# A change to a kernel

A Trainium2 kernel in raw Bass. Each change is traced through the code before it is run; then its result is given, and at the end why.

## The inputs

From the reference program:

~~~python
kernel_name = 'mk_recurrent_d1_jaxref_r8_578c39'
_drawn_inputs = setup_inputs
def setup_inputs(seed: int=0):
    np.random.seed(seed)
    _w = jnp.asarray
    def _L0_attn_setup():
        import jax, jax.numpy as jnp
        import numpy as np
        EMB = 512
        HEADS = 32
        SCALE = 4
        D = EMB // HEADS
        HKV = HEADS // SCALE
        B, S = (2, 256)
        key = jax.random.key(seed)
        ks = jax.random.split(key, 7)
        std = 0.02
        return {'x': jax.random.normal(ks[0], (B, S, EMB), jnp.float32), 'Wq': jax.random.normal(ks[1], (EMB, D, HEADS), jnp.float32) * std, 'bq': jnp.zeros((D, HEADS), jnp.float32), 'Wk': jax.random.normal(ks[2], (EMB, D, HKV), jnp.float32) * std, 'bk': jnp.zeros((D, HKV), jnp.float32), 'Wv': jax.random.normal(ks[3], (EMB, D, HKV), jnp.float32) * std, 'bv': jnp.zeros((D, HKV), jnp.float32)}
    _L0_attn_in = _L0_attn_setup()
    def _L0_ffn_setup():
        import jax, jax.numpy as jnp
        import numpy as np
        RMS_EPS = 1e-05
        key = jax.random.key(seed)
        k1, k2, k3, k4 = jax.random.split(key, 4)
        B, S, H, I = (1, 256, 512, 1792)
        x = jax.random.normal(k1, (B, S, H), dtype=jnp.float32)
        ln_w = jnp.ones((H,), dtype=jnp.float32)
        gate_w = jax.random.normal(k2, (I, H), dtype=jnp.float32) * 0.02
        up_w = jax.random.normal(k3, (I, H), dtype=jnp.float32) * 0.02
        down_w = jax.random.normal(k4, (H, I), dtype=jnp.float32) * 0.02
        return {'x': x, 'ln_w': ln_w, 'gate_w': gate_w, 'up_w': up_w, 'down_w': down_w}
    _L0_ffn_in = _L0_ffn_setup()
    _d = {'L0_attn_x': _L0_attn_in['x'], 'L0_attn_Wq': _L0_attn_in['Wq'], 'L0_attn_bq': _L0_attn_in['bq'], 'L0_attn_Wk': _L0_attn_in['Wk'], 'L0_attn_bk': _L0_attn_in['bk'], 'L0_attn_Wv': _L0_attn_in['Wv'], 'L0_attn_bv': _L0_attn_in['bv'], 'L0_ffn_ln_w': _L0_ffn_in['ln_w'], 'L0_ffn_gate_w': _L0_ffn_in['gate_w'], 'L0_ffn_up_w': _L0_ffn_in['up_w'], 'L0_ffn_down_w': _L0_ffn_in['down_w']}
    _x0 = _d['L0_attn_x']
    _d['L0_attn_x'] = jax.random.normal(jax.random.fold_in(jax.random.key(seed), 1), (1, 2048, 512), dtype=_x0.dtype)
    del _x0
    return _d
def setup_inputs(seed=0):
    import zlib
    import numpy as np
    out = dict(_drawn_inputs(seed))
    spreads = {'L0_attn_bq': (0.0, 0.8),
     'L0_attn_bk': (0.0, 0.8),
     'L0_attn_bv': (0.0, 0.8),
     'L0_ffn_ln_w': (1.0, 0.6)}
    factors = {'L0_attn_Wq': 8.0,
     'L0_attn_Wk': 8.0,
     'L0_attn_Wv': 6.936,
     'L0_ffn_gate_w': 7.871,
     'L0_ffn_up_w': 6.824,
     'L0_ffn_down_w': 6.811}
    for name, (base, spread) in spreads.items():
        noise = np.random.default_rng([zlib.crc32(name.encode()), seed]).standard_normal(out[name].shape)
        drawn = base * np.exp(spread * noise) if base else spread * noise
        out[name] = jnp.asarray(drawn.astype(out[name].dtype))
    for name, factor in factors.items():
        out[name] = (out[name] * factor).astype(out[name].dtype)
    return out
~~~

## The kernel

This version passes the check below. Parts that the changes do not touch are left out, as marked.

~~~python
from contextlib import ExitStack
import concourse.bass as bass
from concourse import mybir
F32 = mybir.dt.float32
F32R = mybir.dt.float32r
ALU = mybir.AluOpType
ACT = mybir.ActivationFunctionType
X = mybir.AxisListType.X
P = 128
EPS = 1e-5
D = 16
HKV = 8
REP = 4
QKV = 3 * D * HKV
DG = D * HKV
HALF = D // 2
WA11, WA12, WA22, WS1, WS2, WS3, WS4 = range(7)
WA21 = WS1
ZB11, ZB21, ZB12, ZB22, ZT1, ZT2, ZT3 = range(7)
ZT4 = ZB12
M1, M2, M3, M4 = (WA11, ZB11), (WA12, ZB21), (WS4, ZB22), (WA22, ZT4)
M5, M6, M7 = (WS1, ZT1), (WS2, ZT2), (WS3, ZT3)
def build(nc, x, wq, bq, wk, bk, wv, bv, lnw, gate_up, down, out):
    T, E = x.shape
    K = E // P
    TB = 512
    J = TB // P
    NI = gate_up.shape[0]
    PAIRS = T // (2 * TB)
    GROUPS = PAIRS * NI
    ITEMS = 2 * GROUPS
    JJ = 2 * J
# ... lines 33 to 35 left out
    GATE_BANK, UP_BANK = 1, 2
    LAST = GROUPS - 1
# ... lines 38 to 40 left out
    w_kept = nc.dram_tensor("w_kept", [NI, P, 14 * 256], F32).ap()
    wd_kept = nc.dram_tensor("wd_kept", [NI, P, 2 * E], F32).ap()
    with ExitStack() as ctx:
# ... lines 44 to 50 left out
        w_ops = sb("w_ops", [P, 2, 2, 7, 256], F32R)
        wd_ops = sb("wd_ops", [P, 3, 2, E], F32R)
        h_hi, h_lo = sb("h_hi", [P, 2, TB], F32R), sb("h_lo", [P, 2, TB], F32R)
        h_kept = sb("h_kept", [P, NI, TB])
        wqkv_hi, wqkv_lo = sb("wqkv_hi", [P, K, QKV], F32R), sb("wqkv_lo", [P, K, QKV], F32R)
        raw = sb("raw", [P, 8 * TB])
        xz = sb("xz", [P, JJ, E])
# ... lines 58 to 61 left out
        scores = sb("scores", [P, 4, D * D])
# ... lines 63 to 65 left out
        lnw_sb = sb("lnw_sb", [P, K])
# ... lines 67 to 76 left out
        gu_raw = raw[:, 0:4 * TB].rearrange("p (s c n) -> p s c n", s=2, n=P)
        w_sum = raw[:, 4 * TB:6 * TB].rearrange("p (m n) -> p m n", n=256)
        wd_raw = raw[:, 6 * TB:8 * TB].rearrange("p (s n) -> p s n", s=2)
        zT = (h_kept[:, NI - 8:NI, :].rearrange("p a b -> p (a b)").rearrange("p (k t) -> p k t", k=K),
              raw[:].rearrange("p (k t) -> p k t", k=K))
        wq_raw = h_kept[:, 0:J, :]
        wqkv_raw = qkv[:, SLOTS - K:SLOTS, :]
        bq_raw = h_kept[:, J, :]
        raw_tiles = raw[:].rearrange("p (j n) -> p j n", n=E)
        fin_x = (xz[:, J:JJ, :], raw_tiles[:, 0:J, :], raw_tiles[:, J:JJ, :], xz[:, J:JJ, :])
        fin_y = xz[:, 0:J, :]
        gu_ps = ps("gu_ps", [P, 4, TB])
        y_ps = ps("y_ps", [P, J, E])
# ... lines 90 to 93 left out
        def bank_c(g):
            return 1 + g % 2
        def qkv_bank(index):
            return 3 * (1 - index % 2)
        def z_bank(j):
            return (0, 1, 3, 2)[j % 4]
        x_in = [sem(f"x_in{j}") for j in range(JJ)]
        gate_in, up_in = [sem(f"gate_in{s}") for s in range(2)], [sem(f"up_in{s}") for s in range(2)]
        wd_in = [sem(f"wd_in{s}") for s in range(2)]
        lnw_in, wkv_in, bias_in = sem("lnw_in"), sem("wkv_in"), sem("bias_in")
        wq_in = [sem(f"wq_in{a}") for a in range(2)]
        w_stored, w_loaded = [sem(f"w_stored{s}") for s in range(2)], [sem(f"w_loaded{s}") for s in range(2)]
# ... lines 106 to 108 left out
        m1_done, m2_done, m3_done, m4_done = sem("m1_done"), sem("m2_done"), sem("m3_done"), sem("m4_done")
        m6_done, m7_done, gate1_done = sem("m6_done"), sem("m7_done"), sem("gate1_done")
# ... lines 111 to 116 left out
        z_hi_done, z_raw_done, t_hi_done = sem("z_hi_done"), sem("z_raw_done"), sem("t_hi_done")
        wqkv_hi_done, exp_done, y_done, table_loaded = sem("wqkv_hi_done"), sem("exp_done"), sem("y_done"), sem("table_loaded")
        c22_done, c12_done, h0_done, h1_done = sem("c22_done"), sem("c12_done"), sem("h0_done"), sem("h1_done")
        w_summed, w_lo_a, w_lo_s = sem("w_summed"), sem("w_lo_a"), sem("w_lo_s")
        bn_done, stats_done, var_done, z_done = sem("bn_done"), sem("stats_done"), sem("var_done"), sem("z_done")
        z_lo_done, t_added, t_lo_done = sem("z_lo_done"), sem("t_added"), sem("t_lo_done")
        wqkv_lo_done, bias_summed, qkv_out = sem("wqkv_lo_done"), sem("bias_summed"), sem("qkv_out")
        attn_step, gated_done, fin_done = sem("attn_step"), sem("gated_done"), sem("fin_done")
# ... lines 125 to 127 left out
        def wait(eng, s, value):
            if value > 0:
                eng.wait_ge(s, value)
# ... lines 131 to 137 left out
        def item_of(pair, blk, n):
            return next(u for u in range(2 * NI * pair, 2 * NI * (pair + 1)) if item(u) == (blk, n))
        def a_pieces(n):
            return n + 2
# ... lines 142 to 150 stand in the diff
                return h_hi[:, u % 2, :], h_lo[:, u % 2, :]
            m, c = divmod(u - FREE, 2)
            return z_hi[:, m, c, :], z_lo[:, m, c, :]
        LATE = ITEMS - 7
        w_late = w_ops[:].rearrange("p a s m n -> p (a s m n)").rearrange("p (u s n) -> p u s n", u=7, s=2)
# ... lines 156 to 159 left out
        def y_ready(pair, blk, j):
            if pair == PAIRS - 1 and blk == 1:
                return J * (ITEMS - 2) + 2 * (j + 1)
            return J * item_of(pair, blk, NI - 1) + j + 1
# ... lines 164 to 172 left out
        def scores_end(pair):
            return places.index((False, 2 * pair + 1, 5)) + 1
        def values_end(tile):
# ... lines 176 to 188 stand in the diff
        def exps_in(g):
            return [p for p in range(JJ) if attn_before(g - 1) < scores_end(p) <= attn_before(g)] if g else []
        def first_reduce(g):
            before = attn_before(g) + shares[g][0]
            return next((q for q in range(before, before + shares[g][1]) if places[q][2] in (1, 3)), 0)
        block = ctx.enter_context(nc.Block())
        @block.sync
        def _(sp):
            def load_x(pair, tiles):
                for j in tiles:
                    if pair:
                        sp.wait_ge(transposed, JJ)
                    sp.dma_start(xz[:, j, :], x_tiles[JJ * pair + j]).then_inc(x_in[j], 16)
            def load_gate(n):
                s = n % 2
# ... lines 204 to 222 stand in the diff
                on_chip, kept = operands(n, n % 2)
                sp.dma_start(kept, on_chip).then_inc(w_stored[n % 2], 16)
            def keep_wd(n):
                sp.wait_ge(wd_lo_done, n + 1)
                sp.dma_start(wd_kept[n], wd_ops[:, n % 3].rearrange("p s n -> p (s n)").bitcast(F32))\
# ... lines 228 to 234 stand in the diff
            def load_wd(u):
                n = item(u)[1]
                if u < NI + 3:
                    sp.wait_ge(wd_stored[u % 3], 16 * ((u - 3) // 3 + 1))
                    sp.wait_ge(wd_stored[n % 3], 16 * (n // 3 + 1))
                sp.wait_ge(d_done, J * (u - 2))
                sp.dma_start(wd_place(u).rearrange("p s n -> p (s n)").bitcast(F32), wd_kept[n]).then_inc(wd_loaded[u % 3], 16)
            def load_late_wd(u):
                sp.wait_ge(m3_done, GROUPS)
                sp.dma_start(wd_place(u).rearrange("p s n -> p (s n)").bitcast(F32), wd_kept[item(u)[1]])\
                  .then_inc(wd_late_loaded[u - LATE], 16)
            def load_fin_x(f):
                if f == 0:
                    sp.wait_ge(transposed, 2 * JJ)
                elif f < 3:
                    sp.wait_ge(t_lo_done, 8)
                else:
                    sp.wait_ge(fin_stored, 16 * J)
                sp.dma_start(fin_x[f], x_blocks[f]).then_inc(fin_x_in[f], 16)
            def store(f, tiles=range(J)):
                for j in tiles:
                    sp.wait_ge(fin_done, J * f + j + 1)
                    sp.dma_start(out_tiles[J * f + j], fin_x[f][:, j, :]).then_inc(fin_stored, 16)
            load_x(0, range(0, J))
            sp.dma_start(lnw_sb[:], lnw).then_inc(lnw_in, 16)
            load_gate(0)
            for a in (0, 2):
                sp.dma_start(wq_raw[:, a:a + 2, :], wq.rearrange("(k p) n -> p k n", p=P)[:, a:a + 2, :])\
                  .then_inc(wq_in[a // 2], 16)
            load_up(0)
            sp.dma_start(wqkv_raw[:, :, DG:2 * DG], wk.rearrange("(k p) n -> p k n", p=P)).then_inc(wkv_in, 16)
            sp.dma_start(wqkv_raw[:, :, 2 * DG:], wv.rearrange("(k p) n -> p k n", p=P)).then_inc(wkv_in, 16)
            load_x(0, (J,))
            sp.dma_start(bq_raw, bq.partition_broadcast(P)).then_inc(bias_in, 16)
            sp.dma_start(bias[:, DG:2 * DG], bk.partition_broadcast(P)).then_inc(bias_in, 16)
            sp.dma_start(bias[:, 2 * DG:], bv.partition_broadcast(P)).then_inc(bias_in, 16)
            load_x(0, range(J + 1, JJ))
            load_gate(1)
            load_up(1)
# ... lines 274 to 293 stand in the diff
                load_wd(u)
                if u == 2 * NI - 4:
                    load_fin_x(0)
            for g in range(NI, GROUPS):
                load_wd(g + NI)
                if NI < g < LAST:
                    load_w(g + 1)
# ... lines 301 to 314 left out
            sp.wait_ge(fin_stored, 16 * J * 4)
        @block.gpsimd
        def _(pool):
# ... lines 318 to 339 left out
            def h_lo_part(u):
# ... lines 341 to 343 left out
                if u < FREE:
                    wait(pool, d_done, J * (u - 1))
                src = h_kept[:, n, :] if blk else h0[:, n % 2, :]
                pool.tensor_tensor(lo, src, hi.bitcast(F32), ALU.subtract).then_inc(h_lo_done, 1)
            def wd_lo_part(n):
                pool.wait_ge(wd_hi_done, n + 1)
                wait(pool, attn_step, first_reduce(n))
# ... lines 351 to 389 left out
        def _(pe):
            def product(acc, g, m, start=False):
                wi, zi = m
                for c in range(2):
                    w_h, w_l = (w_ops[:, g % 2, s, wi, c * P:(c + 1) * P] for s in range(2))
                    pe.matmul(acc, w_h, z_hi[:, zi, c, :], start=start and c == 0, stop=False,
                              skip_group_check=True)
                    pe.matmul(acc, w_h, z_lo[:, zi, c, :], start=False, stop=False, skip_group_check=True)
                    end = pe.matmul(acc, w_l, z_hi[:, zi, c, :], start=False, stop=c == 1,
# ... lines 399 to 408 stand in the diff
                        w_h, w_l = (w_ops[:, g % 2, s, wi, c * P:(c + 1) * P] for s in range(2))
                        first, last = (wi, zi, c) == (*operands[0], 0), (wi, zi, c) == (*operands[1], 1)
                        pe.matmul(acc, w_h, z_hi[:, zi, c, :], start=first, stop=False)
# ... lines 412 to 423 stand in the diff
                pe.wait_ge(w_hi_a, 1)
                pe.wait_ge(z_hi_done, J)
                for n, (wi, zi, c) in enumerate(chunks):
                    pe.matmul(acc, w_ops[:, 0, 0, wi, c * P:(c + 1) * P], z_hi[:, zi, c, :], start=n == 0, stop=False)
                pe.wait_ge(w_lo_a, 1)
                for wi, zi, c in chunks:
                    pe.matmul(acc, w_ops[:, 0, 1, wi, c * P:(c + 1) * P], z_hi[:, zi, c, :], start=False, stop=False)
                pe.wait_ge(z_lo_done, J)
                for n, (wi, zi, c) in enumerate(chunks):
                    end = pe.matmul(acc, w_ops[:, 0, 0, wi, c * P:(c + 1) * P], z_lo[:, zi, c, :], start=False,
                                    stop=n == 3)
                end.then_inc(m2_done, 1)
            def first_up0():
                acc = gu_ps[:, UP_BANK, :]
                chunks = [(wi, zi, c) for wi, zi in ((WA21, ZB11), (WA22, ZB21)) for c in range(2)]
                pe.wait_ge(w_hi_a, 2)
                for n, (wi, zi, c) in enumerate(chunks):
                    w_h = w_ops[:, 0, 0, wi, c * P:(c + 1) * P]
                    pe.matmul(acc, w_h, z_hi[:, zi, c, :], start=n == 0, stop=False)
                    pe.matmul(acc, w_h, z_lo[:, zi, c, :], start=False, stop=False)
                pe.wait_ge(w_lo_a, 2)
                for n, (wi, zi, c) in enumerate(chunks):
# ... lines 446 to 454 stand in the diff
                eight(gu_ps[:, GATE_BANK, :], g, ((WA11, ZB12), (WA12, ZB22))).then_inc(gate1_done, 1)
            def up1(g):
                pe.wait_ge(h0_done, g + 1)
                eight(gu_ps[:, UP_BANK, :], g, ((WA21, ZB12), (WA22, ZB22))).then_inc(m3_done, 1)
# ... lines 459 to 467 stand in the diff
            def m2(g):
# ... lines 469 to 475 stand in the diff
                    pe.wait_ge(h1_done, g)
                else:
                    pe.wait_ge(silu0_done, g)
                product(gu_ps[:, bank_c(g), :], g, M5, start=True)
            def m6(g):
                pe.wait_ge(t_lo_done, 4 * (g // NI) + 3)
                pe.wait_ge(seeded, sevens(g))
                product(gu_ps[:, bank_a(g), :], g, M6).then_inc(m6_done, 1)
            def m7(g):
                pe.wait_ge(u2_done, sevens(g))
                product(gu_ps[:, bank_a(g), :], g, M7).then_inc(m7_done, 1)
            def m4(g):
                pe.wait_ge(t_lo_done, 4 * (g // NI) + 4)
                pe.wait_ge(u3_done, sevens(g))
                product(gu_ps[:, bank_a(g), :], g, M4).then_inc(m4_done, 1)
            def m3(g):
                pe.wait_ge(c22_done, sevens(g))
                product(gu_ps[:, bank_c(g), :], g, M3).then_inc(m3_done, 1)
            def down_wait(u):
# ... lines 495 to 497 left out
                elif u >= LATE:
# ... lines 499 to 501 left out
            def down_tile(u, j):
                blk, n = item(u)
                if n == 0 and u:
                    if blk == 0 or u < 2 * NI:
                        pe.wait_ge(y_done, J * (u // NI - 1) + j + 1)
                    elif j == 1:
                        pe.wait_ge(silu0_done, GROUPS)
                    elif j == 2:
                        pe.wait_ge(c12_done, sevens(LAST))
                    else:
                        pe.wait_ge(h0_done, GROUPS - (j == 0))
                acc = gu_ps[:, j, :] if u >= 2 * NI and blk else y_ps[:, j, :]
                hi, lo = (part[:, j * P:(j + 1) * P] for part in h_place(u))
                wd = wd_place(u)
                pe.matmul(acc, hi, wd[:, 0, :], start=n == 0, stop=False)
                pe.matmul(acc, hi, wd[:, 1, :], start=False, stop=False)
                pe.matmul(acc, lo, wd[:, 0, :], start=False, stop=n == NI - 1).then_inc(d_done, 1)
            def down_product(u):
                down_wait(u)
                for j in range(J):
                    down_tile(u, j)
            def qkv_product(index):
                pair = index // JJ
                j = QKV_ORDER[pair][index % JJ]
                pe.wait_ge(z_lo_done, JJ * pair + j + 1)
                if pair:
                    pe.wait_ge(z_raw_done, 2 * JJ)
                wait(pe, qkv_out, index - 1)
                acc = gu_ps[:, qkv_bank(index), 0:QKV]
                zi, t = 2 * (j // J), slice((j % J) * P, (j % J + 1) * P)
                z_h = [z_hi[:, zi + k // 2, k % 2, t] for k in range(K)]
                z_l = [z_lo[:, zi + k // 2, k % 2, t] for k in range(K)]
                pe.wait_ge(wqkv_hi_done, 2)
                for k in range(K):
                    pe.matmul(acc, z_h[k], wqkv_hi[:, k, :], start=k == 0, stop=False)
                    pe.matmul(acc, z_l[k], wqkv_hi[:, k, :], start=False, stop=False)
                pe.wait_ge(wqkv_lo_done, 2)
                for k in range(K):
                    end = pe.matmul(acc, z_h[k], wqkv_lo[:, k, :], start=False, stop=k == K - 1)
                end.then_inc(qkv_done, 1)
            def transpose_tile(acc, pair, j):
# ... lines 543 to 546 left out
                for k in range(K):
                    end = pe.transpose(acc[:, k * P:(k + 1) * P], xz[:, j, k * P:(k + 1) * P], ident[:])
                end.then_inc(transposed, 1)
            def second_tile(j):
                pe.wait_ge(z_raw_done, j - J + 1)
# ... lines 552 to 567 left out
            gate1(0)
            up1(0)
            for index in range(4, JJ):
                qkv_product(index)
            for g in range(1, NI):
# ... lines 573 to 577 left out
                down_product(g - 1)
                m4(g)
                m3(g)
            def next_tile(j):
                if j < 3:
                    pe.wait_ge(h0_done, NI)
                elif j == 3:
                    pe.wait_ge(c12_done, sevens(NI - 1))
                else:
                    pe.wait_ge(z_raw_done, JJ + j - 3)
                transpose_tile(gu_ps[:, z_bank(j), :], 1, j)
            for j in range(J):
                next_tile(j)
            down_product(NI - 1)
            next_tile(4)
            down_product(NI)
            next_tile(5)
            next_tile(6)
            down_product(NI + 1)
            next_tile(7)
            for u in range(NI + 2, 2 * NI - 1):
# ... lines 599 to 610 stand in the diff
                m2(g)
                m7(g)
                down_product(g + NI - 1)
                m4(g)
                m3(g)
            for u in range(ITEMS - NI - 1, ITEMS - 2):
                down_product(u)
# ... lines 618 to 623 left out
        def _(act):
            def scale(n):
# ... lines 626 to 628 left out
                for k in range(K):
                    a, b = k, K + (k + 2) % K
                    w = gu_raw[:, s, a:b + 1:b - a, :]
                    end = act.activation(w, w, ACT.Copy, scale=lnw_sb[:, k:k + 1])
                end.then_inc(gu_scaled, 1)
            def first_hi(part):
                act.wait_ge((gate_in, up_in)[part][0], 16)
                for m, c, k in first_places(part):
                    end = act.activation(w_ops[:, 0, 0, m, c * P:(c + 1) * P], gu_raw[:, 0, 2 * m + c, :], ACT.Copy,
                                         scale=lnw_sb[:, k:k + 1])
# ... lines 639 to 645 stand in the diff
                               ACT.Copy).then_inc(w_hi_a, 1)
            def hi_s(n):
                act.wait_ge(w_summed, 4 * n)
                act.activation(w_ops[:, n % 2, 0, WS1:WS4 + 1, :].rearrange("p m n -> p (m n)"),
                               w_sum[:].rearrange("p m n -> p (m n)"), ACT.Copy).then_inc(w_hi_s, 1)
            def hi_wd(n):
                act.wait_ge(wd_in[n % 2], 16 * (n // 2 + 1))
                wait(act, d_done, J * (n - 2))
                wait(act, wd_stored[n % 3], 16 * (n // 3))
                act.activation(wd_ops[:, n % 3, 0, :], wd_raw[:, n % 2, :], ACT.Copy).then_inc(wd_hi_done, 1)
            def z_acc(pair, j):
                return gu_ps[:, z_bank(j), :] if pair else y_ps[:, j % J, :]
# ... lines 658 to 662 left out
            def z_hi_tile(pair, j):
                act.wait_ge(transposed, JJ * pair + j + 1)
                zi, t = 2 * (j // J), slice((j % J) * P, (j % J + 1) * P)
                dst = z_hi[:, zi:zi + 2, :, t].rearrange("p m c t -> p (m c) t")
                act.activation(dst, z_acc(pair, j).rearrange("p (k t) -> p k t", k=K), ACT.Copy).then_inc(z_hi_done, 1)
# ... lines 668 to 674 stand in the diff
            def t_hi(pair, n):
                zi, k, b = ((ZT1, 0, 0), (ZT3, 0, 1), (ZT2, 2, 1), (ZT4, 2, 0))[n]
# ... lines 677 to 683 stand in the diff
                if plain(g - 1):
                    act.wait_ge(silu1_done, g)
                else:
                    act.wait_ge(c12_done, sevens(g - 1))
                act.activation(gu_ps[:, bank_b(g), :], gu_ps[:, bank_a(g), :], ACT.Copy).then_inc(seeded, 1)
            def silu0(g):
                act.wait_ge(m2_done, g + 1)
                if g >= 2:
                    act.wait_ge(h_lo_done, item_of((g - 2) // NI, 0, (g - 2) % NI) + 1)
                acc = gu_ps[:, GATE_BANK if plain(g) else bank_b(g), :]
                act.activation(h0[:, g % 2, :], acc, ACT.Silu).then_inc(silu0_done, 1)
            def take_u2(g):
                act.wait_ge(m6_done, sevens(g))
                act.wait_ge(h1_done, g)
                act.activation(u2[:], gu_ps[:, bank_a(g), :], ACT.Copy).then_inc(u2_done, 1)
            def take_u3(g):
                act.wait_ge(m7_done, sevens(g))
# ... lines 701 to 707 stand in the diff
                    act.wait_ge(c12_done, sevens(g))
                    act.activation(u2[:], u2[:], ACT.Silu).then_inc(silu1_done, 1)
            def h_hi_part(u):
                blk, n = item(u)
                g = NI * (u // (2 * NI)) + n
                act.wait_ge(h1_done if blk else h0_done, g + 1)
                if u < FREE:
                    wait(act, d_done, J * (u - 1))
                else:
                    act.wait_ge(m3_done, GROUPS)
                src = h_kept[:, n, :] if blk else h0[:, n % 2, :]
                act.activation(h_place(u)[0], src, ACT.Copy).then_inc(h_hi_done, 1)
# ... lines 720 to 724 left out
            def exps(pairs):
                for p in pairs:
                    act.wait_ge(attn_step, scores_end(p))
                    s = scores[:, 2 * (p % 2):2 * (p % 2) + 2, :].rearrange("p a n -> p (a n)")
                    act.activation(s, s, ACT.Exp, scale=float(D) ** -0.5).then_inc(exp_done, 1)
                if pairs:
                    load_silu()
            def y_out(f, j):
# ... lines 733 to 738 left out
                acc = gu_ps[:, j, :] if f == 3 else y_ps[:, j, :]
                act.activation(fin_y[:, j, :], acc, ACT.Silu).then_inc(y_done, 1)
# ... lines 741 to 748 left out
            for j in range(J):
                z_hi_tile(0, j)
            z_raw_tile(0, 0)
            z_raw_tile(0, 1)
# ... lines 753 to 755 left out
            z_raw_tile(0, 2)
            z_raw_tile(0, 3)
            silu0(0)
            z_tile(J)
            z_tile(J + 1)
            z_hi_tile(0, J)
            z_tile(J + 2)
            z_tile(J + 3)
            z_raw_tile(0, J)
            z_hi_tile(0, J + 1)
            z_hi_tile(0, J + 2)
            z_raw_tile(0, J + 1)
            z_hi_tile(0, J + 3)
            z_raw_tile(0, J + 2)
            z_raw_tile(0, J + 3)
            hi_wd(0)
            h_hi_part(0)
            scale(1)
            hi_a(1)
            t_hi(0, 0)
            silu1(0)
            t_hi(0, 1)
            t_hi(0, 2)
            hi_s(1)
            scale(2)
            for g in range(1, NI):
                if g >= 2:
                    silu1(g - 1)
# ... lines 784 to 800 stand in the diff
            silu1(NI - 1)
            for j in range(J):
                z_hi_tile(1, j)
            h_hi_part(NI)
            z_raw_tile(1, 0)
            for j in range(J):
                y_out(0, j)
            h_hi_part(NI + 1)
            z_raw_tile(1, 1)
            z_raw_tile(1, 2)
            z_hi_tile(1, 4)
            z_raw_tile(1, 3)
            h_hi_part(NI + 2)
            z_hi_tile(1, 5)
            z_raw_tile(1, 4)
            z_hi_tile(1, 6)
            z_raw_tile(1, 5)
            h_hi_part(NI + 3)
            z_raw_tile(1, 6)
            z_hi_tile(1, 7)
            z_raw_tile(1, 7)
            for u in range(NI + 4, 2 * NI):
# ... lines 823 to 838 stand in the diff
                silu0(g)
                take_u3(g)
                exps(exps_in(g))
                if g == LAST:
                    h_hi_part(2 * NI + NI - 1)
                h_hi_part(item_of(1, 0, g - NI))
            silu1(LAST)
            exps(exps_in(GROUPS))
            for u in range(FREE, ITEMS):
                h_hi_part(u)
# ... lines 849 to 851 left out
            exps([p for p in range(JJ) if scores_end(p) > attn_before(GROUPS)])
# ... lines 853 to 855 left out
        def _(dve):
# ... lines 857 to 888 left out
            def z_lo_tile(pair, j):
                bank = gu_ps[:, z_bank(j), :] if pair else y_ps[:, j % J, :]
                zi, t = 2 * (j // J), slice((j % J) * P, (j % J + 1) * P)
                dve.wait_ge(z_hi_done, JJ * pair + j + 1)
                dve.tensor_tensor(z_lo[:, zi:zi + 2, :, t].rearrange("p m c t -> p (m c) t"),
                                  bank.rearrange("p (k t) -> p k t", k=K),
                                  z_hi[:, zi:zi + 2, :, t].rearrange("p m c t -> p (m c) t").bitcast(F32),
                                  ALU.subtract).then_inc(z_lo_done, 1)
            def t_add(pair, n):
                z1, z2 = zT[pair][:, 0:2, :], zT[pair][:, 2:4, :]
                one, two = slice(0, TB), slice(TB, 2 * TB)
                if n == 0:
                    dve.wait_ge(z_raw_done, JJ * (pair + 1))
                    a, b, c = z1[:, :, one], z1[:, :, two], z1[:, :, one]
                elif n == 1:
                    a, b, c = z1[:, :, two], z2[:, :, two], z1[:, :, two]
                elif n == 2:
# ... lines 906 to 911 left out
            def t_lo(pair, n):
                zi, k, b = ((ZT1, 0, 0), (ZT3, 0, 1), (ZT2, 2, 1), (ZT4, 2, 0))[n]
                dve.wait_ge(t_hi_done, 4 * pair + n + 1)
                dve.tensor_tensor(z_lo[:, zi, :, :], zT[pair][:, k:k + 2, b * TB:(b + 1) * TB],
                                  z_hi[:, zi, :, :].bitcast(F32), ALU.subtract).then_inc(t_lo_done, 1)
            def sums(n):
                g = gu_raw[:, n % 2].rearrange("p (m c) n -> p m (c n)", c=2)
                a11, a12, a22, a21 = g[:, 0, :], g[:, 1, :], g[:, 2, :], g[:, 3, :]
                dve.wait_ge(gu_scaled, n)
                wait(dve, w_lo_s, n - 1)
                dve.tensor_tensor(w_sum[:, 0, :], a21, a22, ALU.add).then_inc(w_summed, 1)
                dve.tensor_tensor(w_sum[:, 2, :], a11, a21, ALU.subtract).then_inc(w_summed, 1)
                dve.wait_ge(w_summed, 4 * n - 3)
                dve.tensor_tensor(w_sum[:, 1, :], w_sum[:, 0, :], a11, ALU.subtract).then_inc(w_summed, 1)
                dve.wait_ge(w_summed, 4 * n - 1)
                dve.tensor_tensor(w_sum[:, 3, :], a12, w_sum[:, 1, :], ALU.subtract).then_inc(w_summed, 1)
            def first_lo(part):
                dve.wait_ge(w_hi_a, part + 1)
                for m, c, k in first_places(part):
                    t = slice(c * P, (c + 1) * P)
                    end = dve.scalar_tensor_tensor(w_ops[:, 0, 1, m, t], gu_raw[:, 0, 2 * m + c, :], lnw_sb[:, k:k + 1],
                                                   w_ops[:, 0, 0, m, t].bitcast(F32), ALU.mult, ALU.subtract)
                end.then_inc(w_lo_a, 1)
            def lo_a(n):
                dve.wait_ge(w_hi_a, a_pieces(n))
                dve.tensor_tensor(w_ops[:, n % 2, 1, WA11:WS1, :].rearrange("p m n -> p (m n)"),
                                  gu_raw[:, n % 2, 2 * WA11:2 * WS1, :].rearrange("p c n -> p (c n)"),
                                  w_ops[:, n % 2, 0, WA11:WS1, :].rearrange("p m n -> p (m n)").bitcast(F32),
                                  ALU.subtract).then_inc(w_lo_a, 1)
            def lo_s(n):
                dve.wait_ge(w_hi_s, n)
                dve.tensor_tensor(w_ops[:, n % 2, 1, WS1:WS4 + 1, :].rearrange("p m n -> p (m n)"),
                                  w_sum[:].rearrange("p m n -> p (m n)"),
                                  w_ops[:, n % 2, 0, WS1:WS4 + 1, :].rearrange("p m n -> p (m n)").bitcast(F32),
                                  ALU.subtract).then_inc(w_lo_s, 1)
            def qkv_take(index):
# ... lines 948 to 953 left out
                dve.scalar_tensor_tensor(qkv[:, tile % SLOTS, :], gu_ps[:, bank, 0:QKV], rms[:, tile:tile + 1], bias[:],
                                         ALU.mult, ALU.add).then_inc(qkv_out, 1)
            def c22(g):
                dve.wait_ge(u3_done, sevens(g))
                dve.tensor_tensor(u3[:], gu_ps[:, bank_c(g), :], u3[:], ALU.add).then_inc(c22_done, 1)
            def c12(g):
                dve.wait_ge(m3_done, g + 1)
                dve.wait_ge(u2_done, sevens(g))
                dve.tensor_tensor(u2[:], gu_ps[:, bank_c(g), :], u2[:], ALU.add).then_inc(c12_done, 1)
            def times_up0(g):
                dve.wait_ge(m4_done, g + 1)
                dve.wait_ge(silu0_done, g + 1)
                acc = gu_ps[:, UP_BANK if plain(g) else bank_a(g), :]
                dve.tensor_tensor(h0[:, g % 2, :], h0[:, g % 2, :], acc, ALU.mult).then_inc(h0_done, 1)
            def times_up1(g):
                dve.wait_ge(silu1_done, g + 1)
                if g >= NI:
                    dve.wait_ge(h_lo_done, item_of(0, 1, g - NI) + 1)
                if plain(g):
                    dve.wait_ge(m3_done, g + 1)
                    up = gu_ps[:, UP_BANK, :]
                else:
                    dve.wait_ge(c22_done, sevens(g))
                    up = u3[:]
                dve.tensor_tensor(h_kept[:, g % NI, :], u2[:], up, ALU.mult).then_inc(h1_done, 1)
            def attn_scores(tile, step):
                slot = 2 * (tile // 2 % 2) + tile % 2
# ... lines 981 to 985 left out
                if step == 0:
                    dve.wait_ge(qkv_out, qkv_index(tile) + 1)
# ... lines 988 to 995 left out
            def attn_values(tile, step):
                slot = 2 * (tile // 2 % 2) + tile % 2
# ... lines 998 to 1015 left out
            def attention(steps):
                for _ in range(min(steps, STEPS - taken[0])):
                    values, tile, step = places[taken[0]]
                    wait(dve, attn_step, taken[0])
                    (attn_values if values else attn_scores)(tile, step).then_inc(attn_step, 1)
                    taken[0] += 1
# ... lines 1022 to 1066 left out
            times_up0(0)
# ... lines 1068 to 1073 left out
            lo_a(1)
            sums(1)
            times_up1(0)
            qkv_take(4)
            t_lo(0, 0)
            qkv_take(5)
            t_lo(0, 1)
            lo_s(1)
            qkv_take(6)
            t_lo(0, 2)
            qkv_take(7)
            t_add(0, 3)
            for g in range(1, NI):
                if g > 1:
                    c12(g - 1)
# ... lines 1089 to 1097 stand in the diff
                    later_stats(range(0, J))
                if g == 9:
                    later_stats(range(J, JJ))
# ... lines 1101 to 1104 left out
                        normalise_tile(1, j)
                if g == 13:
                    for j in range(J, JJ):
# ... lines 1108 to 1115 stand in the diff
            c12(NI - 1)
            times_up1(NI - 1)
            for j in range(JJ):
# ... lines 1119 to 1121 left out
            for n, steps in enumerate(BURST_SHARES):
                attention(steps)
                if n < JJ:
# ... lines 1125 to 1139 stand in the diff
                if g - NI in FINISH_IN:
                    finish(1, FINISH_IN.index(g - NI))
                attention(shares[g][1])
                c22(g)
                attention(shares[g][2])
                times_up0(g)
                attention(shares[g][3])
            c12(LAST)
            times_up1(LAST)
            attention(6)
            for j in range(J):
                finish(2, j)
                attention(2)
            attention(STEPS)
            for j in range(J):
                finish(3, j)
def kernel(L0_attn_x, L0_attn_Wq, L0_attn_bq, L0_attn_Wk, L0_attn_bk, L0_attn_Wv, L0_attn_bv,
# ... lines 1157 to 1160 left out
    _, T, E = L0_attn_x.shape
    I = L0_ffn_gate_w.shape[0]
    def expand(w):
        return np.asarray(w).reshape(I // P, P, E // P, P).transpose(0, 3, 2, 1)
    arrays = {
        "x": np.asarray(L0_attn_x).reshape(T, E),
        "wq": np.asarray(L0_attn_Wq).reshape(E, -1),
        "bq": np.asarray(L0_attn_bq).reshape(-1),
        "wk": np.asarray(L0_attn_Wk).reshape(E, -1),
        "bk": np.asarray(L0_attn_bk).reshape(-1),
        "wv": np.asarray(L0_attn_Wv).transpose(0, 2, 1).reshape(E, -1),
        "bv": np.asarray(L0_attn_bv).T.reshape(-1),
        "lnw": np.asarray(L0_ffn_ln_w).reshape(E // P, P).T,
        "gate_up": np.concatenate([expand(L0_ffn_gate_w), np.roll(expand(L0_ffn_up_w), -2, 2)], 2)
                     .reshape(I // P, P, 2 * E),
        "down": np.asarray(L0_ffn_down_w).T.reshape(I // P, P, E),
# ... lines 1177 to 1181 left out
    out = nc.dram_tensor("out", (T, E), F32, kind="ExternalOutput").ap()
    build(nc, *args, out)
    r = run_bass_kernel_spmd(nc, [arrays], core_ids=[0])
    return np.asarray(r.results[0]["out"]).reshape(1, T, E)
~~~

## The check

Each version is built for the chip and then run in the instruction-level simulator with its race detector on. The run must end, and the outputs must be finite and agree with the reference within bounds. A version can fail by a data race, a semaphore race, a deadlock, NaN or inf, wrong values, a read of memory that it has not written, or a refusal by the build. The simulator fills memory that was never written with NaN and refuses most reads of bytes that still belong to an earlier tile.

## Change 1, to the kernel above

~~~diff
--- before.py
+++ after.py
@@ -142,9 +142,11 @@
         def first_places(part):
             return [(2 * part + c // 2, c % 2, (c + 2 * part) % K) for c in range(K)]
         def sevens(g):
-            return g - g // NI
+            return g
         def plain(g):
-            return g % NI == 0
+            return g == 0
+        def stores_before(n):
+            return max(0, n // 2 - (n % 2 == 0))
         FREE = ITEMS - NI + 1
         def h_place(u):
             if u < FREE:
@@ -176,13 +178,13 @@
             return places.index((True, tile, 6)) + 1
         PAIR_SHARES = (((0, 0, 0, 0), (0, 0, 0, 0), (0, 0, 1, 0), (1, 3, 2, 0), (1, 2, 1, 1), (0, 3, 1, 0),
                         (1, 3, 1, 0), (1, 4, 1, 0), (1, 0, 2, 1), (0, 2, 0, 0), (1, 1, 1, 1), (0, 3, 1, 0),
-                        (0, 1, 1, 1), (0, 2, 2, 1)),
-                       ((0, 0, 5, 0), (0, 5, 4, 0), (0, 5, 2, 0), (0, 4, 2, 0), (1, 6, 1, 1), (1, 6, 3, 0),
+                        (0, 1, 1, 1), (0, 0, 2, 0)),
+                       ((0, 2, 3, 0), (0, 5, 4, 0), (0, 5, 2, 0), (0, 4, 2, 0), (1, 6, 1, 1), (1, 6, 3, 0),
                         (1, 4, 2, 0), (1, 6, 1, 1), (0, 6, 3, 0), (1, 5, 2, 0), (1, 6, 3, 1), (0, 4, 3, 0),
                         (1, 5, 2, 0), (1, 6, 3, 1)))
         FINISH_IN = (3, 4, 6, 7)
         shares = PAIR_SHARES[0] + PAIR_SHARES[1]
-        BURST_SHARES = (2, 2, 2, 3, 4, 4, 5, 4, 3)
+        BURST_SHARES = (2, 3, 3, 4, 4, 4, 5, 4, 3)
         BURST = sum(BURST_SHARES)
         def attn_before(g):
             return min(STEPS, sum(sum(s) for s in shares[:g]) + (BURST if g >= NI else 0))
@@ -204,19 +206,17 @@
                 if n >= 2:
                     sp.wait_ge(w_lo_a, a_pieces(n - 2))
                     wait(sp, w_summed, 4 * (n - 2))
-                sp.dma_start(gu_raw[:, s, 0:K, :], gate_up[n, :, 0:E].rearrange("p (c n) -> p c n", n=P))\
+                sp.dma_start(gu_raw[:, s, 0:K, :], gate_up[n % NI, :, 0:E].rearrange("p (c n) -> p c n", n=P))\
                   .then_inc(gate_in[s], 16)
             def load_up(n):
                 s = n % 2
-                sp.dma_start(gu_raw[:, s, K:2 * K, :], gate_up[n, :, E:2 * E].rearrange("p (c n) -> p c n", n=P))\
+                sp.dma_start(gu_raw[:, s, K:2 * K, :], gate_up[n % NI, :, E:2 * E].rearrange("p (c n) -> p c n", n=P))\
                   .then_inc(up_in[s], 16)
             def load_down(n):
                 wait(sp, wd_lo_done, n - 1)
                 sp.dma_start(wd_raw[:, n % 2, :], down[n]).then_inc(wd_in[n % 2], 16)
             def operands(n, slot):
-                m = 4 if plain(n) else 7
-                return (w_ops[:, slot, :, 0:m, :].bitcast(F32),
-                        w_kept[n, :, 0:2 * m * 256].rearrange("p (s m n) -> p s m n", s=2, n=256))
+                return (w_ops[:, slot].bitcast(F32), w_kept[n].rearrange("p (s m n) -> p s m n", s=2, n=256))
             def keep_w(n):
                 sp.wait_ge(w_lo_a, a_pieces(n))
                 wait(sp, w_lo_s, n)
@@ -228,7 +228,7 @@
                   .then_inc(wd_stored[n % 3], 16)
             def load_w(g):
                 n, s = g % NI, g % 2
-                sp.wait_ge(w_stored[s], 16 * (NI // 2))
+                sp.wait_ge(w_stored[s], 16 * stores_before(NI + s))
                 sp.wait_ge(m3_done, g - 1)
                 on_chip, kept = operands(n, s)
                 sp.dma_start(on_chip, kept).then_inc(w_loaded[s], 16)
@@ -274,20 +274,19 @@
             load_down(0)
             load_down(1)
             for g in range(NI):
-                if g + 2 < NI:
+                if g + 2 <= NI:
                     load_gate(g + 2)
                     load_up(g + 2)
                 if g == 3:
                     load_x(1, range(JJ))
-                keep_w(g)
                 if g:
+                    keep_w(g)
                     keep_wd(g - 1)
                     if g + 1 < NI:
                         load_down(g + 1)
             load_wd(NI)
             load_wd(NI + 1)
             keep_wd(NI - 1)
-            load_w(NI)
             load_w(NI + 1)
             load_wd(NI + 2)
             for u in range(NI + 3, 2 * NI):
@@ -399,10 +398,10 @@
                                     skip_group_check=True)
                 return end
             def need_a(g):
-                if g < NI:
+                if g <= NI:
                     pe.wait_ge(w_lo_a, a_pieces(g))
                 else:
-                    pe.wait_ge(w_loaded[g % 2], 16 * ((g - NI) // 2 + 1))
+                    pe.wait_ge(w_loaded[g % 2], 16 * ((g - NI - 1) // 2 + 1))
             def eight(acc, g, operands):
                 for wi, zi in operands:
                     for c in range(2):
@@ -412,12 +411,6 @@
                         pe.matmul(acc, w_h, z_lo[:, zi, c, :], start=False, stop=False)
                         end = pe.matmul(acc, w_l, z_hi[:, zi, c, :], start=False, stop=last)
                 return end
-            def gate0(g):
-                acc = gu_ps[:, GATE_BANK, :]
-                need_a(g)
-                pe.wait_ge(z_lo_done, 2 * JJ)
-                pe.wait_ge(z_raw_done, 2 * JJ)
-                eight(acc, g, ((WA11, ZB11), (WA12, ZB21))).then_inc(m2_done, 1)
             def first_gate0():
                 acc = gu_ps[:, GATE_BANK, :]
                 chunks = [(wi, zi, c) for wi, zi in ((WA11, ZB11), (WA12, ZB21)) for c in range(2)]
@@ -446,9 +439,6 @@
                     end = pe.matmul(acc, w_ops[:, 0, 1, wi, c * P:(c + 1) * P], z_hi[:, zi, c, :], start=False,
                                     stop=n == 3)
                 end.then_inc(m4_done, 1)
-            def up0(g):
-                pe.wait_ge(c12_done, sevens(g))
-                eight(gu_ps[:, UP_BANK, :], g, ((WA21, ZB11), (WA22, ZB21))).then_inc(m4_done, 1)
             def gate1(g):
                 pe.wait_ge(z_lo_done, JJ * (g // NI + 1))
                 pe.wait_ge(silu0_done, g + 1)
@@ -459,9 +449,12 @@
             def m1(g):
                 need_a(g)
                 if plain(g - 1):
-                    pe.wait_ge(qkv_out, JJ - 1 if g < NI else 2 * JJ)
+                    pe.wait_ge(qkv_out, JJ - 1)
                 elif g == 2:
                     pe.wait_ge(qkv_out, JJ)
+                elif g == NI:
+                    pe.wait_ge(z_raw_done, 2 * JJ)
+                    pe.wait_ge(qkv_out, 2 * JJ)
                 elif not plain(g - 2):
                     pe.wait_ge(h0_done, g - 1)
                 product(gu_ps[:, bank_a(g), :], g, M1, start=True).then_inc(m1_done, 1)
@@ -469,7 +462,7 @@
                 pe.wait_ge(seeded, sevens(g))
                 product(gu_ps[:, bank_b(g), :], g, M2).then_inc(m2_done, 1)
             def m5(g):
-                if g < NI:
+                if g <= NI:
                     pe.wait_ge(w_lo_s, g)
                 pe.wait_ge(t_lo_done, 4 * (g // NI) + 1)
                 if plain(g - 1):
@@ -599,12 +592,7 @@
                 down_product(u)
                 if u - NI - 2 < JJ:
                     qkv_product(JJ + u - NI - 2)
-            gate0(NI)
-            up0(NI)
-            down_product(2 * NI - 1)
-            gate1(NI)
-            up1(NI)
-            for g in range(NI + 1, GROUPS):
+            for g in range(NI, GROUPS):
                 m1(g)
                 m5(g)
                 m6(g)
@@ -639,7 +627,7 @@
                 end.then_inc(w_hi_a, 1)
             def hi_a(n):
                 wait(act, m3_done, n - 1)
-                wait(act, w_stored[n % 2], 16 * (n // 2))
+                wait(act, w_stored[n % 2], 16 * stores_before(n))
                 act.wait_ge(gu_scaled, n)
                 act.activation(w_ops[:, n % 2, 0, WA11:WS1, :].rearrange("p m n -> p (m n)"),
                                gu_raw[:, n % 2, 2 * WA11:2 * WS1, :].rearrange("p c n -> p (c n)"),
@@ -668,7 +656,7 @@
             def z_raw_tile(pair, j):
                 act.wait_ge(z_lo_done, JJ * pair + j + 1)
                 if pair and j == 0:
-                    act.wait_ge(w_lo_s, NI - 1)
+                    act.wait_ge(w_lo_s, NI)
                     act.wait_ge(wd_lo_done, NI)
                 act.activation(zT[pair][:, :, j * P:(j + 1) * P], z_acc(pair, j).rearrange("p (k t) -> p k t", k=K),
                                ACT.Copy).then_inc(z_raw_done, 1)
@@ -677,7 +665,7 @@
                 act.wait_ge(t_added, 4 * pair + n + 1)
                 if zi == ZT4:
                     act.wait_ge(qkv_done, JJ * (pair + 1) - (pair == 0))
-                    act.wait_ge(m3_done, NI * pair + 1)
+                    act.wait_ge(m3_done, NI if pair else 1)
                 act.activation(z_hi[:, zi, :, :], zT[pair][:, k:k + 2, b * TB:(b + 1) * TB], ACT.Copy).then_inc(t_hi_done, 1)
             def seed(g):
                 act.wait_ge(m1_done, sevens(g))
@@ -701,7 +689,7 @@
                 act.activation(u3[:], gu_ps[:, bank_a(g), :], ACT.Copy).then_inc(u3_done, 1)
             def silu1(g):
                 if plain(g):
-                    act.wait_ge(gate1_done, g // NI + 1)
+                    act.wait_ge(gate1_done, 1)
                     wait(act, h1_done, g)
                     act.activation(u2[:], gu_ps[:, GATE_BANK, :], ACT.Silu).then_inc(silu1_done, 1)
                 else:
@@ -784,17 +772,16 @@
                 seed(g)
                 if g == 1:
                     t_hi(0, 3)
-                if g + 1 < NI:
-                    hi_a(g + 1)
+                hi_a(g + 1)
                 hi_wd(g)
                 take_u2(g)
                 silu0(g)
-                if 2 < g < NI - 1:
+                if g > 2:
                     hi_s(g + 1)
                 take_u3(g)
                 if g <= 2:
                     hi_s(g + 1)
-                if g + 2 < NI:
+                if g + 2 <= NI:
                     scale(g + 2)
                 exps(exps_in(g))
                 h_hi_part(g)
@@ -823,16 +810,14 @@
                 h_hi_part(u)
                 if u - NI - 4 < 3:
                     t_hi(1, u - NI - 4)
+                if u == 2 * NI - 3:
+                    t_hi(1, 3)
             exps(exps_in(NI))
-            silu0(NI)
-            h_hi_part(item_of(1, 0, 0))
-            silu1(NI)
-            for g in range(NI + 1, GROUPS):
-                if g > NI + 1:
+            for g in range(NI, GROUPS):
+                if g > NI:
                     silu1(g - 1)
                 seed(g)
                 if g == NI + 1:
-                    t_hi(1, 3)
                     for j in range(J):
                         y_out(1, j)
                 take_u2(g)
@@ -1089,9 +1074,8 @@
                 attention(shares[g][0])
                 if g > 1:
                     times_up1(g - 1)
-                if g + 1 < NI:
-                    sums(g + 1)
-                    lo_a(g + 1)
+                sums(g + 1)
+                lo_a(g + 1)
                 if g == 1:
                     t_lo(0, 3)
                 if g == 8:
@@ -1108,8 +1092,7 @@
                         normalise_tile(1, j)
                 attention(shares[g][1])
                 c22(g)
-                if g + 1 < NI:
-                    lo_s(g + 1)
+                lo_s(g + 1)
                 attention(shares[g][2])
                 times_up0(g)
                 attention(shares[g][3])
@@ -1125,15 +1108,11 @@
                     qkv_take(JJ + n)
                 if n < 3:
                     t_lo(1, n)
+            t_lo(1, 3)
             for j in range(J):
                 finish(0, j)
-            attention(shares[NI][1])
-            times_up0(NI)
-            attention(shares[NI][2])
-            times_up1(NI)
-            t_lo(1, 3)
-            for g in range(NI + 1, GROUPS):
-                if g > NI + 1:
+            for g in range(NI, GROUPS):
+                if g > NI:
                     c12(g - 1)
                     attention(shares[g][0])
                     times_up1(g - 1)
~~~

### Trace

1. The diff in order, with NI = 14, JJ = 8, GROUPS = 28.
 - `sevens`, `plain`, `stores_before`: only group 0 stays plain; group 14 becomes a seven-product group; counts on m1_done, seeded, u2_done, c22_done and c12_done move.
 - `PAIR_SHARES`, `BURST_SHARES`: attention steps are redistributed.
 - `load_gate`/`load_up`: index `n % NI`; `operands` covers all seven operands; `load_w` takes a new w_stored count.
 - SP loop: loads for n = 14, no keep of group 0, no `load_w(NI)`.
 - PE: `need_a`, `m1`, `m5` changed; `gate0` and `up0` removed; the second loop starts at 14.
 - ACT: `hi_a`, `z_raw_tile`, `t_hi` and `silu1` waits; `hi_a(14)`, `hi_s(14)`, `scale(14)`; `t_hi(1, 3)` moved earlier.
 - DVE: `sums(14)`, `lo_a(14)`, `lo_s(14)`; `t_lo(1, 3)` moved; loop from 14.

2. Stores and slots. Stores now happen for n = 1..13. Odd slot: 1,3,..,13 = 7; even slot: 2,..,12 = 6. `stores_before(14)` = 7 - 1 = 6 and `stores_before(15)` = 7. `hi_a(2)` gets 0, and `m3_done >= 1` frees slot 0 of group 0. `hi_a(14)` waits m3_done 13 (group 12 done) and w_stored[0] at 96 (store of 12). These counts agree. `w_kept[0]` is never written; loads cover g = 15..27, n = 1..13, so it is never read.

3. Loads. `load_w(15)`: slot 1, w_stored[1] at 112, m3_done 14. `load_w(16)`: slot 0, w_stored[0] at 96, m3_done 15, so group 14 has left the slot. `need_a(15)`: w_loaded[1] at 16; `need_a(16)`: (16-15)//2+1 = 1, so 16; `need_a(27)`: 12//2+1 = 7, and slot 1 loads 15,17,..,27 are 7. Closed.

4. Preparation of group 14. `load_gate(14)` at SP trip 12 waits w_lo_a 14 and w_summed 48, the uses of item 12. `scale(14)` is ACT trip 12, `hi_a(14)` trip 13, w_hi_a reaches 2 + 14 = 16 = `a_pieces(14)`. `sums(14)` waits gu_scaled 14 and w_lo_s 13; `hi_s(14)` waits w_summed 56; `lo_s(14)` waits w_hi_s 14. The waits in `scale` (lines 626 to 628) are left out. `gate_up[14 % 14]` stays in bounds.

5. Does zT[1], which is `raw`, overwrite gu_raw or w_sum too early? `z_raw_tile(1, 0)` now has `act.wait_ge(w_lo_s, NI)`. The 14th w_lo_s follows the last read of w_sum, and `lo_a(14)` stands ahead of it on the in-order Vector queue; `hi_s(14)` needed all of `sums(14)`. That line covers the overlay.

6. Banks of group 14. bank_a and bank_b are in left-out lines, but the waits fix them: the final `down_tile` waits silu0_done GROUPS for bank 1 and h0_done for banks 0 and 3, c12_done for bank 2, so bank_b(27) = 1, bank_a(27) = 3, bank_a(26) = 0. With two groups alternating and bank_c(14) = 1, group 14 has a = 0, b = 2, c = 1. This also fits `m1(1)` waiting qkv_out 7 (index 6, bank 3) and `m1(2)` waiting 8 (index 7, bank 0).

7. Are these banks free in time? `m1(14)` waits z_raw_done 16 and qkv_out 16, so all pair-1 transposes and projections have been read. `m5(14)` waits silu0_done 14 and t_lo_done 5. `seed(14)` waits m1_done 14 and c12_done 13. No collision shows.

8. What do the written bits hold? `product` for M2 has `start=False` everywhere: `product(gu_ps[:, bank_b(g), :], g, M2)`. It is meant to add onto the seed ACT wrote by `act.activation(gu_ps[:, bank_b(g), :], gu_ps[:, bank_a(g), :], ACT.Copy)`. The Trainium skill's PSUM page says ScalarE writes leave the bits alone, and that a matmul without the first flag overwrites where the bit is clear. So bank 2 must have its 512 bits set by earlier TensorE writes.

9. Last TensorE writes to bank 2 before `m2(14)`. `next_tile(7)` uses z_bank(7) = 2. After it come `down_product` for u = 16..27 into y_ps (`u >= 2 * NI` is false), `qkv_product` in banks 3 and 0, `m1(14)` in 0, `m5(14)` in 1, `m6(14)` in 0. Nothing touches bank 2. Formerly `up0(14)` and `up1(14)` wrote it whole with a start, and group 15 seeded bank 1, which `gate0`/`gate1` had written whole.

10. What `next_tile(7)` leaves: `for k in range(K): end = pe.transpose(acc[:, k * P:(k + 1) * P], ...)`, four fp32 transposes of 128 columns in one bank. Each must overwrite, for before `next_tile(3)` put tile 3 there the bank held products of groups 1..13 with bits set; without the clearing flag an fp32 transpose would add to what the bank holds. With the flag, each clears the bits of the whole 2 KiB bank on its quadrants, then sets its own 128 columns. After k = 3 only columns 384..511 are set; 0..383 are clear.

11. Follow it: `seed(14)` puts M1 in bank 2. The first M2 matmul (512 columns, no flag) finds columns 0..383 clear, overwrites the seed and sets the bits; later ones add. Columns 384..511 hold M1 + M2, columns 0..383 only M2. `silu0(14)` reads this as gate block 0, so `h0` is wrong for 384 of the 512 tokens of that block in one of fourteen slices of the hidden size. The values are finite. `skip_group_check=True` on these matmuls removes the complaint about the group.

12. Do the other first uses have the same hole? Bank 0 begins with `m1(14)`, start=True over 512 columns, so M6, M7 and M4 add properly. Bank 1 begins with `m5(14)`, start=True. Group 15 seeds bank 1, whole after `m5(14)`; group 16 seeds bank 2, whole after M2 of 14. Group 1 seeds bank 1 after `gate1(0)`; group 2 seeds bank 2 after `m5(1)`. Only group 14 is hit.

13. `t_hi(1, 3)` overwrites ZB12 in z_hi. It waits qkv_done 16 and m3_done 14; ACT reaches it after h_hi_part(25), which needs down item 23, while `qkv_product(15)` comes right after item 23 on PE. The first printed PE wait on `t_lo(1, 3)`, which follows it, is in `m4(14)` (t_lo_done 8). `t_add(1, 3)` is left out.

14. Attention shares: pair-0 steps go from 49 to 46 and the burst from 31 to 32. `exps(exps_in(NI))` stands after the h_hi loop, while `qkv_take` inside the burst feeds PE. Whether a value step falls too early depends on `places`, left out; no hang can be shown.

15. Weighing: the certain fault is the lost M1 in bank 2 of group 14, on every schedule. A hang from the step order is possible but unshown. Losing a whole product out of a gate half changes the output well beyond rounding. The forecast is finite but wrong values in the third block of 512 tokens.

Verdict before the run: it gives wrong values (chance of passing: 8 in 100).

### Result

The version failed with a data race.

~~~text
RaceCondition: Single-core race (core 0)
WRITE(scores) without proper synchronization with prior op READ(scores) which is DVE instruction #333, but this WRITE is only synchronized with DVE instructions through #332.
Prior Instruction I-4994 : DVE TensorTensor wait:S[exp_done]>=3 out=[dt.float32@prod_set:[[1024, 128], [1, 1024]]] in=[dt.float32@scores_set:[[1024, 128], [16, 8], [0, 8], [1, 16]], dt.float32@qkv_set+1792:[[4608, 128], [0, 8], [1, 128]]] op=AluOpType.mult  update:S[attn_step]++1
Current Instruction I-3968 : ACT Activation wait:S[attn_step]>=50 out=[dt.float32@scores_set:[[1024, 128], [1, 512]]] in=[dt.float32@scores_set:[[1024, 128], [1, 512]], 0, 0.25, 0] func=ActivationFunctionType.Exp  update:S[exp_done]++1
~~~

## Trying a fix

The current write is an ACT Exp over score slots 0 and 1 after `attn_step` 50; the prior read is the Vector multiply of tile 4, which already has `exp_done` 3. Pair 2 had therefore been exponentiated, and this Exp is likely its second pass, since `places` is left out. `attn_before(13)` is 44 and `attn_before(14)` is 46 + 32 = 78, so 50 belongs to `exps_in(14)`. `exps(exps_in(NI))` before the loop serves it; the loop, which the change now starts at `NI`, calls `exps(exps_in(g))` for 14 again. The wait for 50 orders nothing after tile 4's reads, and exp of exp would be wrong anyway. Each pair needs one Exp. Keeping the early call preserves its place before group 14. The calls for 1 to 13, 15 to 27 and `GROUPS` are single.

~~~diff
--- before.py
+++ after.py
@@ -824,5 +824,6 @@
                 silu0(g)
                 take_u3(g)
-                exps(exps_in(g))
+                if g > NI:
+                    exps(exps_in(g))
                 if g == LAST:
                     h_hi_part(2 * NI + NI - 1)
~~~

Group 14 now skips the second call, so `exp_done` again counts each pair once and no Exp follows the reads of its scores. The early call needs only burst steps that come before any wait on group 14, so a deadlock is unlikely. The larger risk is the fault of steps 8 to 11: cleared bits in bank 2 would make M2 of group 14 overwrite the seed, and the race would have hidden those wrong values. Chance of passing: 35 in 100.

The patched version gave wrong values.

~~~text
output 0 (1, 2048, 512): relative error 5.847e-02 (under 2e-2 is asked for); farthest at (0, 1313, 377): 1096.6334228515625 for 642.889892578125
~~~

### A second try, on top of the first

The run shows that the first fault is gone and that another, which it hid, now shows: the bit fault of trace steps 8 to 11. Row 1313 is 1024 + 289, so it lies in the third block of 512 tokens, at column 289 of the bank, inside the cleared columns 0 to 383. `next_tile(7)` leaves in bank 2 the bits of its last 128-column transpose only; the first M2 product of group 14 then overwrites the seed there. The change exposed this by removing `up0(NI)` and `up1(NI)`, which wrote the bank whole. One TensorE write of 512 columns with `start=True`, after the last reads of tile 7 and before the seed, would repair this. In `m1(14)`, `z_raw_done` 16 covers those reads, and `m1_done`, raised later on the same queue, holds back `seed(14)`. By step 12 the other seeded banks are whole.

~~~diff
--- before.py
+++ after.py
@@ -456,4 +456,6 @@
                     pe.wait_ge(z_raw_done, 2 * JJ)
                     pe.wait_ge(qkv_out, 2 * JJ)
+                    pe.matmul(gu_ps[:, bank_b(g), :], w_ops[:, g % 2, 0, WA11, 0:P], z_hi[:, ZB11, 0, :],
+                              start=True, stop=True)
                 elif not plain(g - 2):
                     pe.wait_ge(h0_done, g - 1)
~~~

The added product sets the bits of all 512 columns of bank 2; the seed then replaces its data and leaves the bits, so M2 adds everywhere. Its operands are those of M1, already waited for, and it raises no semaphore, so no count moves. The risk is that `bank_b(14)`, a left-out line, is another bank, or that a further fault adds to the error. The position of the farthest value speaks against both. Chance of passing: 88 in 100.

The patched version passed the check.

The pass confirms the two patches together: the scores of each pair in `exps_in(14)` are exponentiated once, and M2 of group 14 adds onto the seed. The added product was not run alone, and the patched version was not run on a chip. That `bank_b(14)` is bank 2 was inferred from printed waits, its own line being left out; the added line names the bank as `bank_b(g)`, so the pass does not show which bank it is. The faults are cured with the change kept whole. The price is one extra matmul, whose result the seed overwrites. One farthest value does not show that only columns 0 to 383 were wrong.

## Why change 1 failed

By the code, an in-place Exp has to run once per pair; formerly the loop began at `NI + 1`. By the Trainium skill's PSUM page, a ScalarE seed is added to only where TensorE left the bit set; formerly group 14 had no seed, and its `up0` and `gate0` began their banks whole with a start, so it is the new `seed(14)` that meets the partial bits. A chip could be harmed by both: doubled exponentials, whose extra increments let later `exp_done` waits pass early, and a lost seed (not run).

The trace in hindsight. Step 14 went wrong. It noted that "`exps(exps_in(NI))` stands after the h_hi loop", looked only for a hang, and left the matter to the unprinted `places`. It did not ask whether the loop, now starting at 14, calls the same list. Step 1 recorded "the second loop starts at 14" only for PE and "loop from 14" for DVE; its ACT entry left out that the ACT loop also starts at 14. `places` is not needed to see the repeat: any nonempty list is processed twice.

Step 14 also miscounted: the old BURST_SHARES sum to 29, not 31. Step 9 listed down item 27 before `m2(14)`, although it comes after `m7(14)`; this does not change its conclusion about bank 2.

Steps 8 to 11 found a real second fault, which the race hid in the first run. The farthest value of the first try lay in the block that step 15 forecast, and the patched version, with `bank_b(14)` written whole before the seed, passed. Step 15 was wrong in naming that fault alone as certain, and so in its forecast of wrong values in place of a race, though the repeated exponential was equally certain and was reported first.

To carry over. When a change widens a loop to take in an iteration that used to be peeled off, list each call of the peeled code and of the loop body for that index. Check that every in-place update and semaphore increment happens as often as its readers and waits expect. Check too what the removed peeled code left behind, such as written bits in a bank that the loop body relies on.
